# Fast-path threshold of the GAT layers, and where the sync queue waits for the edge scatters before the attention loads

A Trainium2 kernel in raw Bass, reviewed for correctness before it was run.

## The reference

~~~python
import numpy as np
import jax
import jax.numpy as jnp
def _softmax(x, axis=-1):
    return jax.nn.softmax(x, axis=axis)
def _gelu(x):
    return jax.nn.gelu(x, approximate=True)
def _silu(x):
    return jax.nn.silu(x)
def _sigmoid(x):
    return jax.nn.sigmoid(x)
def _layernorm(x, axis=-1, eps=1e-05):
    m = jnp.mean(x, axis=axis, keepdims=True)
    v = jnp.var(x, axis=axis, keepdims=True)
    return (x - m) / jnp.sqrt(v + eps)
def _scatter_add(tgt, idx, src, axis=0):
    return tgt.at[idx].add(src)
def _segment_sum(src, seg, n):
    return jax.ops.segment_sum(src, seg, n)
kernel_name = 'mk_gnn_resnorm_d2_gnn_r32_467bbf'
def setup_inputs(seed: int=0):
    np.random.seed(seed)
    _w = jnp.asarray
    def _rec_inputs():
        import jax
        import jax.numpy as jnp
        _gk = jax.random.key(seed)
        x = -0.0001006 + 1 * jax.random.normal(jax.random.fold_in(_gk, 1), (3125, 96), jnp.float32)
        src = jax.random.randint(jax.random.fold_in(_gk, 2), (100000,), 0, 3125, jnp.int32)
        dst = jnp.minimum((3125 * jax.random.uniform(jax.random.fold_in(_gk, 3), (100000,)) ** 2.0).astype(jnp.int32), 99999)
        _o = jnp.argsort(dst, stable=True)
        src = src[_o]
        dst = dst[_o]
        return (x, src, dst)
    x, src, dst = _rec_inputs()
    def _L0_gnn_setup():
        import jax, jax.numpy as jnp
        import numpy as np
        N_NODES = 50000
        N_EDGES = 25000
        D_MODEL = 96
        HEADS = 4
        key = jax.random.key(seed)
        ks = jax.random.split(key, 6)
        scale = 1.0 / np.sqrt(D_MODEL)
        return {'embeds': jax.random.normal(ks[0], (N_NODES, D_MODEL), dtype=jnp.float32), 'qW': jax.random.normal(ks[1], (D_MODEL, D_MODEL), dtype=jnp.float32) * scale, 'kW': jax.random.normal(ks[2], (D_MODEL, D_MODEL), dtype=jnp.float32) * scale, 'vW': jax.random.normal(ks[3], (D_MODEL, D_MODEL), dtype=jnp.float32) * scale, 'rows': jax.random.randint(ks[4], (N_EDGES,), 0, N_NODES, dtype=jnp.int32), 'cols': jax.random.randint(ks[5], (N_EDGES,), 0, N_NODES, dtype=jnp.int32)}
    _L0_gnn_all = _L0_gnn_setup()
    _L0_gnn_in = {k: v for k, v in _L0_gnn_all.items() if k in ('qW', 'kW', 'vW')}
    del _L0_gnn_all
    def _L1_gnn_setup():
        import jax, jax.numpy as jnp
        import numpy as np
        N_NODES = 50000
        N_EDGES = 25000
        DIM = 96
        HEADS = 4
        LAYERS = 3
        NEG_SLOPE = 0.2
        def _gat_layer(x, src, dst, W, a_src, a_dst, b):
            N = x.shape[0]
            H, C = a_src.shape
            h = (x @ W).reshape(N, H, C)
            alpha_s = jnp.einsum('nhc,hc->nh', h, a_src)
            alpha_d = jnp.einsum('nhc,hc->nh', h, a_dst)
            e = jax.nn.leaky_relu(alpha_s[src] + alpha_d[dst], NEG_SLOPE)
            m = jax.ops.segment_max(e, dst, num_segments=N)
            m = jnp.where(jnp.isfinite(m), m, 0.0)
            ex = jnp.exp(e - m[dst])
            den = jax.ops.segment_sum(ex, dst, num_segments=N)
            alpha = ex / (den[dst] + 1e-16)
            msg = h[src] * alpha[:, :, None]
            out = jax.ops.segment_sum(msg, dst, num_segments=N)
            return out.reshape(N, H * C) + b
        key = jax.random.key(seed)
        ks = jax.random.split(key, 6)
        C = DIM // HEADS
        x = jax.random.normal(ks[0], (N_NODES, DIM), dtype=jnp.float32)
        edge_index = jax.random.randint(ks[1], (2, N_EDGES), 0, N_NODES, dtype=jnp.int32)
        W = jax.random.normal(ks[2], (LAYERS, DIM, DIM), dtype=jnp.float32) * (1.0 / np.sqrt(DIM))
        att_src = jax.random.normal(ks[3], (LAYERS, HEADS, C), dtype=jnp.float32) * (1.0 / np.sqrt(C))
        att_dst = jax.random.normal(ks[4], (LAYERS, HEADS, C), dtype=jnp.float32) * (1.0 / np.sqrt(C))
        bias = jnp.zeros((LAYERS, DIM), dtype=jnp.float32)
        return {'x': x, 'edge_index': edge_index, 'W': W, 'att_src': att_src, 'att_dst': att_dst, 'bias': bias}
    _L1_gnn_all = _L1_gnn_setup()
    _L1_gnn_in = {k: v for k, v in _L1_gnn_all.items() if k in ('W', 'att_src', 'att_dst', 'bias')}
    del _L1_gnn_all
    return {'x': x, 'src': src, 'dst': dst, 'L0_gnn_qW': _L0_gnn_in['qW'], 'L0_gnn_kW': _L0_gnn_in['kW'], 'L0_gnn_vW': _L0_gnn_in['vW'], 'L1_gnn_W': _L1_gnn_in['W'], 'L1_gnn_att_src': _L1_gnn_in['att_src'], 'L1_gnn_att_dst': _L1_gnn_in['att_dst'], 'L1_gnn_bias': _L1_gnn_in['bias']}
def reference(x, src, dst, L0_gnn_qW, L0_gnn_kW, L0_gnn_vW, L1_gnn_W, L1_gnn_att_src, L1_gnn_att_dst, L1_gnn_bias):
    import jax
    import jax.numpy as jnp
    def _L0_gnn_ref(embeds, qW, kW, vW, rows, cols):
        import jax, jax.numpy as jnp
        import numpy as np
        N_NODES = 50000
        N_EDGES = 25000
        D_MODEL = 96
        HEADS = 4
        nvar, d = embeds.shape
        dh = d // HEADS
        e = rows.shape[0]
        q = (embeds[rows] @ qW).reshape(e, HEADS, dh)
        k = (embeds[cols] @ kW).reshape(e, HEADS, dh)
        v = (embeds[cols] @ vW).reshape(e, HEADS, dh)
        scores = jnp.clip(jnp.einsum('ehd,ehd->eh', q, k), -10.0, 10.0)
        exp_s = jnp.exp(scores)
        norms = jax.ops.segment_sum(exp_s, rows, num_segments=nvar)[rows]
        w = exp_s / (norms + 1e-08)
        res = jax.ops.segment_sum(w[:, :, None] * v, rows, num_segments=nvar).reshape(nvar, d)
        return embeds + res
    def _L1_gnn_ref(x, edge_index, W, att_src, att_dst, bias):
        import jax, jax.numpy as jnp
        import numpy as np
        N_NODES = 50000
        N_EDGES = 25000
        DIM = 96
        HEADS = 4
        LAYERS = 3
        NEG_SLOPE = 0.2
        def _gat_layer(x, src, dst, W, a_src, a_dst, b):
            N = x.shape[0]
            H, C = a_src.shape
            h = (x @ W).reshape(N, H, C)
            alpha_s = jnp.einsum('nhc,hc->nh', h, a_src)
            alpha_d = jnp.einsum('nhc,hc->nh', h, a_dst)
            e = jax.nn.leaky_relu(alpha_s[src] + alpha_d[dst], NEG_SLOPE)
            m = jax.ops.segment_max(e, dst, num_segments=N)
            m = jnp.where(jnp.isfinite(m), m, 0.0)
            ex = jnp.exp(e - m[dst])
            den = jax.ops.segment_sum(ex, dst, num_segments=N)
            alpha = ex / (den[dst] + 1e-16)
            msg = h[src] * alpha[:, :, None]
            out = jax.ops.segment_sum(msg, dst, num_segments=N)
            return out.reshape(N, H * C) + b
        src = edge_index[0]
        dst = edge_index[1]
        for l in range(W.shape[0]):
            x = jax.nn.relu(_gat_layer(x, src, dst, W[l], att_src[l], att_dst[l], bias[l]))
        return x
    edge_index = jnp.stack([src, dst])
    x = _layernorm(x + _L0_gnn_ref(x, L0_gnn_qW, L0_gnn_kW, L0_gnn_vW, src, dst), axis=-1)
    x = _layernorm(x + _L1_gnn_ref(x, edge_index, L1_gnn_W, L1_gnn_att_src, L1_gnn_att_dst, L1_gnn_bias), axis=-1)
    return x
_drawn_inputs = setup_inputs
def setup_inputs(seed=0):
    import zlib
    import numpy as np
    out = dict(_drawn_inputs(seed))
    spreads = {'L1_gnn_bias': (0.0, 0.1)}
    factors = {}
    for name, (base, spread) in spreads.items():
        noise = np.random.default_rng([zlib.crc32(name.encode()), seed]).standard_normal(out[name].shape)
        drawn = base * np.exp(spread * noise) if base else spread * noise
        out[name] = jnp.asarray(drawn.astype(out[name].dtype))
    for name, factor in factors.items():
        out[name] = (out[name] * factor).astype(out[name].dtype)
    return out
~~~

## The kernel before

This version passed the check below.

Parts that the change does not touch are left out, as marked.

~~~python
from contextlib import ExitStack
import concourse.bass as bass
from concourse import mybir
F32 = mybir.dt.float32
BF16 = mybir.dt.bfloat16
I32 = mybir.dt.int32
U32 = mybir.dt.uint32
U16 = mybir.dt.uint16
ALU = mybir.AluOpType
ACT = mybir.ActivationFunctionType
AX_X = mybir.AxisListType.X
RMAX = bass.bass_isa.ReduceOp.max
P = 128
HEADS = 4
HS = 32
PLANES = 4
RING = 5
BIG = 1.0e30
LAYERS = 3
SPREAD = 7.0
COUNT = 256.0
OWN = 7
CLIPPED = 3
SKEW = 6
E_HI = 22026.465794806718
def build(nc, x, src, dst, q_w, k_w, v_w, gat_w, att_src, att_dst, gat_b, out):
    N, D = x.shape
    E = src.shape[0]
    DH = D // HEADS
    NB = -(-N // P)
    NR = NB * P
    FB = 5
    FC = FB * P
    NFC = NB // FB
    CH = 448
    NCH = -(-N // CH)
    NC = NCH * CH
    TAIL = N - (NB - 1) * P
    EP = 125
    ET = E // EP
    SET = 4
    SETS = ET // SET
    EARLY = 16
    EARLY_SETS = EARLY * sum(range(PLANES)) // SET
    INTO = [SETS - EARLY_SETS + EARLY * (PLANES - 1 - q) for q in range(PLANES)]
    CELLS = NR * NR
    HC = HEADS * HS + 2 * HEADS
    STEPS = NB // FB * NB
    AW = 400
    NA = NR // AW
    UR = 10
    ZN = CELLS // P // NR
    assert EP * ET == E and SETS % 4 == 0 and EARLY_SETS % 4 == 0 and SET == PLANES and sum(INTO) == ET and NB % RING == 0 and CELLS + EP < 2 ** 24
    with ExitStack() as ctx:
        def sb(name, shape, dt, span=ctx):
            return span.enter_context(nc.sbuf_tensor(name, shape, dt))
        def stage():
            return ExitStack()
        def psum(name, shape):
            return ctx.enter_context(nc.psum_tensor(name, shape, F32))
        def sem(name):
            return ctx.enter_context(nc.semaphore(name))
        plane = [nc.dram_tensor(f"plane{i}", (CELLS + P, 1), U16).ap() for i in range(PLANES)]
        plane_v = [a[0:CELLS, :].rearrange("(b p f) o -> b p (f o)", p=P, f=NR) for a in plane]
        counts = nc.dram_tensor("counts", (NR, NR), F32).ap()
        parts_q = nc.dram_tensor("parts_q", (P, 2, HEADS, NR), BF16).ap()
        parts_k = nc.dram_tensor("parts_k", (P, 2, HEADS, NR), BF16).ap()
        ROWS_Q, ROWS_K = ((0, 0, 1, 1), (0, 2, 1, 2)), ((0, 1, 0, 1), (2, 0, 2, 1))
        counts16 = nc.dram_tensor("counts16", (NR, NR), BF16).ap()
        ident = sb("ident", [P, P], F32)
        ident16 = sb("ident16", [P, P], BF16)
        den_sel = sb("den_sel", [P, P], F32)
        ones = sb("ones", [P, P], F32)
        zero16 = sb("zero16", [P, 512], BF16)
        feat_x1 = sb("feat_x1", [P, 2 * NR], F32)
        featT = feat_x1[:, 0:NR]
        x1 = feat_x1[:, NR:].rearrange("p (b f) -> p b f", f=P)
        outT = sb("outT", [P, NR], F32)
        total = outT[:, 0:NB * HEADS * (DH + 1)].rearrange("p (b h f) -> p b h f", h=HEADS, f=DH + 1)
        v_sb = sb("v_sb", [P, NB, P], F32)
        h_sb = v_sb
        sums0 = v_sb
        square = outT[:, 0:NB * D].rearrange("p (b f) -> p b f", f=D)
        w_gat = sb("w_gat", [P, P], F32)
        w_gatT = sb("w_gatT", [P, P], F32)
        att_blk = sb("att_blk", [P, 2 * HEADS], F32)
        bias = sb("bias", [P, 1], F32)
        bias_row = sb("bias_row", [P, D], F32)
        eps = sb("eps", [P, 1], F32)
        w_cat = sb("w_cat", [P, HC], F32)
        wad = sb("wad", [P, HEADS, P], F32)
        logit = sb("logit", [P, NB, 2 * HEADS], F32)
        stat = sb("stat", [P, 4, NB], F32)
        step_max = sb("step_max", [P, RING], F32)
        extreme = sb("extreme", [P, 2 * HEADS + 1], F32)
        extremes = sb("extremes", [P, 2 * HEADS + 1], F32)
        spread = sb("spread", [P, HEADS + 2], F32)
        rden = sb("rden", [P, NB, HEADS], F32)
        minus10 = sb("minus10", [P, 1], F32)
        plus10 = sb("plus10", [P, 1], F32)
        route_f = sb("route_f", [1, 3], F32)
        route = sb("route", [1, 3], I32)
        early = ctx.enter_context(stage())
        x_sb = sb("x_sb", [P, NB, D], F32, early)
        with stage() as span:
            w_pad = sb("w_pad", [P, 3, P], F32, span)
            zeros = sb("zeros", [P, NR], U16, span)
            lower = sb("lower", [EP, EP], BF16, span)
            dump_i = sb("dump_i", [EP, 1], I32, span)
            dump = sb("dump", [EP, 1], F32, span)
            src_sb = sb("src_sb", [EP, ET], I32, span)
            dst_sb = sb("dst_sb", [EP, ET], I32, span)
            key = sb("key", [EP, ET], F32, span)
            keyd = sb("keyd", [EP, ET], F32, span)
            diag = sb("diag", [EP, 2, SET * EP], F32, span)
            same = sb("same", [EP, 2, SET * EP], BF16, span)
            earlier = sb("earlier", [EP, 2, SET * EP], BF16, span)
            n_earlier = sb("n_earlier", [EP, 2, SET], F32, span)
            kfirst = sb("kfirst", [EP, 2, SET], F32, span)
            cell = sb("cell", [EP, 4, SET], U32, span)
            addend = sb("addend", [EP, 4, SET], U16, span)
            piece = sb("piece", [P, 2, 3, NR], BF16, span)
            rest = sb("rest", [P, 2, AW], F32, span)
        with stage() as span:
            pl_in = sb("pl_in", [P, RING, PLANES, FC], U16, span)
            v_in = sb("v_in", [P, RING, P], F32, span)
            k_in = sb("k_in", [P, RING, 2, HEADS, P], BF16, span)
            q_first = sb("q_first", [P, HEADS, NR], BF16, span)[:]
            q_second = feat_x1[:].bitcast(BF16).rearrange("p (h n) -> p h n", h=HEADS)
            cnt = sb("cnt", [P, RING, FC], F32, span)
            cnt16 = sb("cnt16", [P, RING, FC], BF16, span)
            cntT = sb("cntT", [P, FB, RING * P], BF16, span)
            wts = sb("wts", [P, UR, FC], F32, span)
        early.close()
        with stage() as span:
            g_hold = sb("g_hold", [P, NB * P], F32, span)
            h_in = sb("h_in", [P, RING, P], F32, span)
            c_in = sb("c_in", [P, RING, CH], F32, span)
            as_in = sb("as_in", [P, RING, HEADS], F32, span)
            g_wts = sb("g_wts", [P, RING, HEADS * CH], F32, span)
            g_num = sb("g_num", [P, CH], F32, span)
            g_den = sb("g_den", [P, CH], F32, span)
            absent = sb("absent", [P, CH], F32, span)
            r_pl = sb("r_pl", [P, PLANES, FC], U16, span)
            r_cnt = sb("r_cnt", [P, FC], F32, span)
            r_out = sb("r_out", [P, FC], F32, span)
            run_max = sb("run_max", [P, HEADS * CH], F32, span)[:]
            all_max = sb("all_max", [P, HEADS * CH], F32, span)[:]
            m_row = sb("m_row", [P, HEADS * CH], F32, span)[:]
        with stage() as span:
            room = sb("room", [P, NB * HEADS * 2 * (DH + 1)], F32, span)
            terms = room[:].rearrange("p (a f) -> p a f", f=2 * (DH + 1))
            sums = room[:, 0:FB * 500].rearrange("p (d f) -> p d f", d=FB)
            x_next = room[:, 0:NB * P].rearrange("p (b f) -> p b f", f=P)
            y_sb = room[:, 0:NB * D].rearrange("p (b f) -> p b f", f=D)
            parts = sb("parts", [P, NB * HEADS, 3, 2 * (DH + 1)], BF16, span)
            neg_as = sb("neg_as", [P, NB, HEADS], F32, span)
            scale_s = sb("scale_s", [P, NB, HEADS, 2], F32, span)
            scale_d = sb("scale_d", [P, 2, NB, HEADS], F32, span)
            ad_row = sb("ad_row", [P, HEADS, NR], F32, span)
            c16 = sb("c16", [P, RING, FC], BF16, span)
            chosen = sb("chosen", [P, UR, FC], BF16, span)
        acc = psum("acc", [P, 8, 512])
        psS = acc[:, 0:4]
        psO = acc[:, 4]
        psP = acc[:, 5:7]
        psK = [acc[:, 4], acc[:, 7]]
        psD = acc[:, 7]
        psU = [acc[:, 0:2, 0:FC // 2], acc[:, 2:4, 0:FC // 2]]
        psV = acc[:, 4:8:2, 0:FC // 2]
        psT = acc[:, 5].bitcast(BF16)
        G4 = [(m, g, min(4, NB - g)) for m, g in enumerate(range(0, NB, 4))]
        G3 = [(m, g, min(3, NB - g)) for m, g in enumerate(range(0, NB, 3))]
        LPREP = 2 + 2 * len(G3)
        MAXOPS = 1 + NB * (1 + HEADS)
        s_init = sem("s_init")
        s_pool0 = sem("s_pool0")
        s_edges = sem("s_edges")
        s_x = sem("s_x")
        s_zero = [[sem(f"s_zero{i}{u}") for u in "ab"] for i in range(PLANES)]
        s_chain = sem("s_chain")
        s_diag = sem("s_diag")
        s_key = sem("s_key")
        s_keyrow = sem("s_keyrow")
        s_dup = sem("s_dup")
        s_cell = sem("s_cell")
        s_same = sem("s_same")
        s_landed = sem("s_landed")
        s_scat = [sem(f"s_scat{i}") for i in range(PLANES)]
        s_pm = sem("s_pm")
        s_pe = sem("s_pe")
        s_plane = [sem(f"s_plane{i}") for i in range(RING)]
        s_kv = [sem(f"s_kv{i}") for i in range(RING)]
        s_pair = sem("s_pair")
        s_cnt = sem("s_cnt")
        s_qc = sem("s_qc")
        s_qk = sem("s_qk")
        s_exp = sem("s_exp")
        s_clip = sem("s_clip")
        s_w = sem("s_w")
        s_wlast = sem("s_wlast")
        s_pv = sem("s_pv")
        s_tr = sem("s_tr")
        s_trev = sem("s_trev")
        s_store = sem("s_store")
        s_rsum, s_rpl, s_rop, s_rtr, s_rev, s_rst = (sem(n) for n in ("s_rsum", "s_rpl", "s_rop", "s_rtr", "s_rev", "s_rst"))
        s_proj = sem("s_proj")
        s_first = sem("s_first")
        s_second = sem("s_second")
        s_rest = sem("s_rest")
        s_piece = sem("s_piece")
        s_parts = sem("s_parts")
        s_read = sem("s_read")
        s_c16 = sem("s_c16")
        s_tot = sem("s_tot")
        s_num = sem("s_num")
        s_den = sem("s_den")
        s_res = sem("s_res")
        s_ep = sem("s_ep")
        s_b1 = sem("s_b1")
        s_b1e = sem("s_b1e")
        s_x1 = sem("s_x1")
        s_b2 = sem("s_b2")
        s_b2e = sem("s_b2e")
        s_lw = sem("s_lw")
        s_lp = sem("s_lp")
        s_lpe = sem("s_lpe")
        s_wad = sem("s_wad")
        s_ad = sem("s_ad")
        s_c = [sem(f"s_c{i}") for i in range(RING)]
        s_rm = sem("s_rm")
        s_amax = sem("s_amax")
        s_m = sem("s_m")
        s_z = sem("s_z")
        s_zm = sem("s_zm")
        s_ez = sem("s_ez")
        s_gw = sem("s_gw")
        s_gpv = sem("s_gpv")
        s_relu = sem("s_relu")
        s_layer = sem("s_layer")
        s_f = sem("s_f")
        s_fe = sem("s_fe")
        s_var = sem("s_var")
        s_std = sem("s_std")
        s_lay = sem("s_lay")
        s_lay2 = sem("s_lay2")
        s_own = sem("s_own")
        s_route = sem("s_route")
        s_ext = sem("s_ext")
        s_ar = sem("s_ar")
        s_sc = sem("s_sc")
        s_sce = sem("s_sce")
        s_term = sem("s_term")
        s_part = sem("s_part")
        s_low = sem("s_low")
        s_adr = sem("s_adr")
        s_adre = sem("s_adre")
        s_fc = [sem(f"s_fc{i}") for i in range(RING)]
        s_chosen = sem("s_chosen")
        s_sign = sem("s_sign")
        s_chlast = sem("s_chlast")
        s_head = sem("s_head")
        s_fsum = sem("s_fsum")
        s_comb = sem("s_comb")
        s_xn = sem("s_xn")
        s_xt = sem("s_xt")
        s_xte = sem("s_xte")
        s_stand = sem("s_stand")
        s_fin = sem("s_fin")
        s_out = sem("s_out")
        def heads(ap):
            return ap.rearrange("p (h c) -> p h c", h=HEADS)
        def stand(eng):
            eng.sem_inc(s_stand, 1)
        def one(ap):
            return ap.rearrange("p b f -> p (b f)")
        block = ctx.enter_context(nc.Block())
        @block.sync
        def _(sp):
            sp.dma_start(src_sb[:], src.rearrange("(p t) -> p t", p=EP)).then_inc(s_edges, 16)
            sp.dma_start(dst_sb[:], dst.rearrange("(p t) -> p t", p=EP)).then_inc(s_edges, 16)
            sp.wait_ge(s_init, 1)
            sp.dma_start(x_sb[:, 0:NB - 1, :], x[0:(NB - 1) * P, :].rearrange("(b p) d -> p b d", p=P)).then_inc(s_x, 16)
            sp.dma_start(x_sb[0:TAIL, NB - 1, :], x[(NB - 1) * P:N, :]).then_inc(s_x, 16)
            for j, w in enumerate((q_w, k_w, v_w)):
                sp.dma_start(heads(w_pad[0:D, j, :])[:, :, 0:DH], heads(w)).then_inc(s_x, 16)
            for i in range(PLANES):
                flat = plane[i][0:CELLS, :].rearrange("(p a f) o -> p a (f o)", p=P, a=ZN)
                for u in range(2):
                    sp.dma_start(flat[:, u, :], zeros[:]).then_inc(s_zero[i][u], 16)
                with sp.Fori(1, ZN // 2) as k:
                    for u in range(2):
                        sp.wait_ge(s_zero[i][u], 16 * k)
                        sp.dma_start(one(flat[:, bass.ds(2 * k + u, 1), :]), zeros[:]).then_inc(s_zero[i][u], 16)
                for a in range(ZN // 2 * 2, ZN):
                    sp.wait_ge(s_zero[i][a % 2], 16 * (a // 2))
                    sp.dma_start(flat[:, a, :], zeros[:]).then_inc(s_zero[i][a % 2], 16)
            for t, (rows_of, dest) in enumerate(((ROWS_Q, parts_q), (ROWS_K, parts_k))):
                sp.wait_ge(s_piece, (t + 1) * NA)
                for k in range(2):
                    for g in range(4):
                        for h in range(HEADS):
                            sp.dma_start(dest[g * HS:(g + 1) * HS, k, h, :], piece[h * HS:(h + 1) * HS, t, rows_of[k][g], :]
                                         ).then_inc(s_parts, 16)
            sp.wait_ge(s_parts, 16 * 64)
            for i in range(PLANES):
                sp.wait_ge(s_scat[i], 16 * INTO[i])
            sp.dma_start(q_first, parts_q[:, 0, :, :]).then_inc(s_qc, 16)
            sp.dma_start(q_second, parts_q[:, 1, :, :]).then_inc(s_qc, 16)
            with sp.Fori(0, NFC) as c:
                with sp.Fori(0, NB // RING) as i:
                    for j in range(RING):
                        n = c * NB + i * RING + j
                        blk = i * RING + j
                        sp.wait_ge(s_qk, HEADS * (n + 1))
                        sp.dma_start(k_in[:, j].rearrange("p k h f -> p (k h) f"),
                                     parts_k.rearrange("p k h n -> p (k h) n")[:, :, bass.ds(blk * P, P)]).then_inc(s_kv[j], 16)
                        sp.wait_ge(s_pv, HEADS * (n + 1))
                        sp.dma_start(v_in[:, j, :], one(v_sb[:, bass.ds(blk, 1), :])).then_inc(s_kv[j], 16)
                        sp.wait_ge(s_cnt, n + 1)
                        for q in range(PLANES):
                            sp.dma_start(pl_in[:, j, q, :],
                                         plane_v[q][bass.ds(blk, 1), :, bass.ds(c * FC, FC)].rearrange("b p f -> p (b f)")
                                         ).then_inc(s_plane[j], 16)
            sp.wait_ge(s_store, 16 * (STEPS // RING) + 16)
            with sp.Fori(0, LAYERS) as l:
                sp.wait_ge(s_b2e, len(G4))
                sp.wait_ge(s_layer, l + 1)
                for h in range(HEADS):
                    rows = slice(HS * h, HS * h + DH)
                    sp.dma_start(heads(w_gat[rows, :])[:, :, 0:DH],
                                 gat_w[bass.ds(l, 1), DH * h:DH * h + DH, :].rearrange("l k (h c) -> k (l h) c", h=HEADS)
                                 ).then_inc(s_lw, 16)
                    sp.dma_start(att_blk[rows, h:h + 1],
                                 att_src[bass.ds(l, 1), h:h + 1, :].rearrange("l h c -> c (l h)")).then_inc(s_lw, 16)
                    sp.dma_start(att_blk[rows, HEADS + h:HEADS + h + 1],
                                 att_dst[bass.ds(l, 1), h:h + 1, :].rearrange("l h c -> c (l h)")).then_inc(s_lw, 16)
                    sp.dma_start(bias[rows, :],
                                 gat_b[bass.ds(l, 1), DH * h:DH * h + DH].rearrange("l c -> c l")).then_inc(s_lw, 16)
                sp.dma_start(bias_row[:], gat_b[bass.ds(l, 1), :].partition_broadcast(P).rearrange("p l c -> p (l c)")).then_inc(s_lw, 16)
                sp.wait_ge(s_route, l + 1)
                stand(sp)
                general = sp.value_load(route[0:1, 0:1], min_val=0, max_val=1)
                g = sp.value_load(route[0:1, 1:2], min_val=0, max_val=LAYERS)
                f = sp.value_load(route[0:1, 2:3], min_val=0, max_val=LAYERS)
                with sp.If(general == 1):
                    sp.wait_ge(s_adre, (l + 1) * (NR // AW) * HEADS + HEADS)
                    stand(sp)
                    with sp.Fori(0, NFC) as c:
                        with sp.Fori(0, NB) as b:
                            sp.wait_ge(s_rsum, g * STEPS + c * NB + b + 1)
                            for q in range(PLANES):
                                sp.dma_start(r_pl[:, q, :],
                                             plane_v[q][bass.ds(b, 1), :, bass.ds(c * FC, FC)].rearrange("b p f -> p (b f)")
                                             ).then_inc(s_rpl, 16)
                    sp.wait_ge(s_rst, 16 * (g + 1) * STEPS + 16)
                    stand(sp)
                    counts_v = counts.rearrange("(b p) f -> b p f", p=P)
                    def load(c, blk, j):
                        sp.dma_start(c_in[:, j, :], counts_v[bass.ds(blk, 1), :, bass.ds(c * CH, CH)]
                                     .rearrange("b p f -> p (b f)")).then_inc(s_c[j], 16)
                        sp.dma_start(h_in[:, j, :], one(h_sb[:, bass.ds(blk, 1), :])).then_inc(s_c[j], 16)
                        sp.dma_start(as_in[:, j, :], one(logit[:, bass.ds(blk, 1), 0:HEADS])).then_inc(s_c[j], 16)
                    with sp.Fori(0, NCH) as c:
                        t = g * NCH + c
                        sp.wait_ge(s_gpv, t * NB + RING)
                        for j in range(RING):
                            load(c, j, j)
                        with sp.Fori(1, NB // RING) as i:
                            for j in range(RING):
                                sp.wait_ge(s_rm, t * MAXOPS + 1 + (1 + HEADS) * (i * RING + j - RING + 1))
                                load(c, i * RING + j, j)
                        sp.wait_ge(s_rm, (t + 1) * MAXOPS)
                        stand(sp)
                        with sp.Fori(0, NB // RING) as i:
                            for j in range(RING):
                                sp.wait_ge(s_gpv, t * NB + i * RING + j + 1)
                                load(c, i * RING + j, j)
                with sp.Else():
                    counts16_v = counts16.rearrange("(b p) f -> b p f", p=P)
                    with sp.Fori(0, NFC) as c:
                        with sp.Fori(0, NFC) as i:
                            for j in range(RING):
                                n = (f * NFC + c) * NB + i * RING + j
                                sp.wait_ge(s_head, HEADS * n + HEADS)
                                sp.dma_start(c16[:, j, :], counts16_v[bass.ds(i * RING + j, 1), :, bass.ds(c * FC, FC)]
                                             .rearrange("b p f -> p (b f)")).then_inc(s_fc[j], 16)
            sp.wait_ge(s_fin, 1)
            sp.dma_start(out[0:(NB - 1) * P, :].rearrange("(b p) d -> p b d", p=P), y_sb[:, 0:NB - 1, :]).then_inc(s_out, 16)
            sp.dma_start(out[(NB - 1) * P:N, :], y_sb[0:TAIL, NB - 1, :]).then_inc(s_out, 16)
            sp.wait_ge(s_out, 32)
        @block.gpsimd
        def _(pool):
            nc.gpsimd.memset(ones[:], 1.0).then_inc(s_pool0, 1)
            nc.gpsimd.memset(den_sel[:], 0.0).then_inc(s_pool0, 1)
            pool.wait_ge(s_pool0, 2)
            nc.gpsimd.affine_select(out=ident[:], in_=ones[:], compare_op=ALU.is_equal, fill=0.0, base=0,
                                    pattern=[[-1, P]], channel_multiplier=1).then_inc(s_pool0, 1)
            nc.gpsimd.affine_select(out=heads(den_sel[:]), in_=heads(den_sel[:]), compare_op=ALU.not_equal, fill=1.0,
                                    base=-DH, pattern=[[-HS, HEADS], [0, HS]], channel_multiplier=1).then_inc(s_pool0, 1)
            nc.gpsimd.affine_select(out=lower[:], in_=ones[0:EP, 0:EP], compare_op=ALU.is_gt, fill=0.0, base=0,
                                    pattern=[[-1, EP]], channel_multiplier=1).then_inc(s_pool0, 1)
            nc.gpsimd.affine_select(out=ident16[:], in_=ones[:], compare_op=ALU.is_equal, fill=0.0, base=0,
                                    pattern=[[-1, P]], channel_multiplier=1).then_inc(s_pool0, 1)
            nc.gpsimd.iota(dump_i[:], [[0, 1]], base=CELLS, channel_multiplier=1).then_inc(s_pool0, 1)
            pool.sem_inc(s_amax, 1)
            pool.sem_inc(s_comb, 1)
            def scatter_set(g, slot, into):
                pool.wait_ge(s_cell, g + 1)
                for k, (q, before) in enumerate(into):
                    if not isinstance(before, int) or before > 0:
                        pool.wait_ge(s_scat[q], 16 * before)
                    stand(pool)
                    nc.gpsimd.indirect_dma_start(plane[q], bass.IndirectOffsetOnAxis(cell[:, slot, k:k + 1], 0),
                                                 addend[:, slot, k:k + 1], None, compute_op=ALU.add).then_inc(s_scat[q], 16)
                pool.sem_inc(s_landed, 1)
            def cleared(q):
                for u in range(2):
                    pool.wait_ge(s_zero[q][u], 16 * ((ZN + 1 - u) // 2))
            pool.sem_inc(s_landed, 3)
            order = [q for planes in range(1, PLANES) for r in range(EARLY) for q in range(planes)]
            for g in range(EARLY_SETS):
                into = []
                for t in range(g * SET, (g + 1) * SET):
                    q, before = order[t], order[:t].count(order[t])
                    if before == 0:
                        cleared(q)
                    into.append((q, before))
                scatter_set(g, g % 4, into)
            cleared(PLANES - 1)
            scatter_set(EARLY_SETS, 0, [(q, INTO[q] - (SETS - EARLY_SETS)) for q in range(PLANES)])
            for g in range(1, 4):
                scatter_set(EARLY_SETS + g, g, [(q, INTO[q] - (SETS - EARLY_SETS) + g) for q in range(PLANES)])
            with pool.Fori(EARLY_SETS // 4 + 1, SETS // 4) as i:
                for slot in range(4):
                    g = i * 4 + slot
                    scatter_set(g, slot, [(q, g + (INTO[q] - SETS)) for q in range(PLANES)])
            with pool.Fori(0, STEPS // RING) as i:
                for j in range(RING):
                    n = i * RING + j
                    for h in range(CLIPPED):
                        pool.wait_ge(s_cnt, n + 1 + RING)
                        pool.wait_ge(s_exp, n * HEADS + h + 1)
                        stand(pool)
                        w = wts[:, (j * HEADS + h) % UR, :]
                        nc.gpsimd.tensor_tensor(w, w, cnt[:, j, :], ALU.mult).then_inc(s_w, 1)
            with pool.Fori(0, LAYERS) as l:
                pool.wait_ge(s_ext, l + 1)
                stand(pool)
                nc.gpsimd.partition_all_reduce(extremes[:], extreme[:], P, RMAX).then_inc(s_ar, 1)
                pool.wait_ge(s_route, l + 1)
                stand(pool)
                general = pool.value_load(route[0:1, 0:1], min_val=0, max_val=1)
                g = pool.value_load(route[0:1, 1:2], min_val=0, max_val=LAYERS)
                f = pool.value_load(route[0:1, 2:3], min_val=0, max_val=LAYERS)
                with pool.If(general == 1):
                    with pool.Fori(0, NCH) as c:
                        pool.wait_ge(s_rm, (g * NCH + c + 1) * MAXOPS)
                        stand(pool)
                        nc.gpsimd.partition_all_reduce(all_max, run_max, P, RMAX).then_inc(s_amax, 1)
                with pool.Else():
                    W = DH + 1
                    s4 = sums[:, :, 0:HEADS * 4 * W].rearrange("p d (h f) -> p d h f", h=HEADS)
                    both, low = s4[:, :, :, 0:2 * W], s4[:, :, :, W:2 * W]
                    def mask(t, i, j):
                        n = (t * (NB // RING) + i) * RING + j
                        pool.wait_ge(s_sign, 2 * n + 2)
                        pool.wait_ge(s_fc[j], 16 * (t * (NB // RING) + i + 1))
                        stand(pool)
                        o = chosen[:, (j * HEADS + HEADS - 1) % UR, :]
                        nc.gpsimd.tensor_tensor(o, o, c16[:, j, :], ALU.mult).then_inc(s_chlast, 1)
                    def combine(c, k):
                        t = f * NFC + c
                        if k == 0:
                            pool.wait_ge(s_fsum, (t + 1) * FB + 1)
                        else:
                            pool.wait_ge(s_comb, 4 * t + k + 1)
                        stand(pool)
                        if k == 0:
                            last = nc.gpsimd.tensor_tensor(both, both, s4[:, :, :, 2 * W:4 * W], ALU.add)
                        elif k == 1:
                            last = nc.gpsimd.tensor_tensor(
                                low, sums[:, :, HEADS * 4 * W:HEADS * 5 * W].rearrange("p d (h f) -> p d h f", h=HEADS),
                                low, ALU.subtract)
                        elif k == 2:
                            for b in range(2):
                                v = s4[:, :, :, b * W:(b + 1) * W]
                                last = nc.gpsimd.tensor_tensor(v, v, scale_d[:, b, bass.ds(c * FB, FB), :].unsqueeze(3)
                                                               .to_broadcast([P, FB, HEADS, W]), ALU.mult)
                        else:
                            last = nc.gpsimd.tensor_tensor(total[:, bass.ds(c * FB, FB), :, :], s4[:, :, :, 0:W], low, ALU.add)
                        last.then_inc(s_comb, 1)
                    def chunk(c, before):
                        t = f * NFC + c
                        for j in range(RING):
                            mask(t, 0, j)
                            if before and j >= 1:
                                combine(c - 1, j - 1)
                        with pool.Fori(1, NB // RING) as i:
                            for j in range(RING):
                                mask(t, i, j)
                    chunk(0, False)
                    with pool.Fori(1, NFC) as c:
                        chunk(c, True)
                    for k in range(4):
                        combine(NFC - 1, k)
        @block.tensor
        def _(pe):
            pe.sem_inc(s_pv, HEADS * RING)
            pe.sem_inc(s_tr, RING)
            pe.sem_inc(s_rtr, 1)
            pe.sem_inc(s_gpv, RING)
            pe.sem_inc(s_keyrow, 2)
            pe.sem_inc(s_head, HEADS * RING)
            pe.sem_inc(s_qk, HEADS * RING)
            pe.wait_ge(s_x, 80)
            pe.wait_ge(s_pool0, 7)
            m = 0
            def bank(m):
                if m >= 2:
                    pe.wait_ge(s_pe, m - 1)
                return psP[:, m % 2, :]
# ... lines 523 to 623 left out
            with pe.Fori(0, LAYERS) as l:
# ... lines 625 to 680 left out
                with pe.Else():
# ... lines 682 to 684 left out
                    W = DH + 1
# ... lines 686 to 918 left out
        def _(dve):
# ... lines 920 to 962 left out
            NDUP = 8
# ... lines 964 to 1003 left out
            def pair(n, k, j, q):
                if q == 0:
                    dve.wait_ge(s_plane[j], 16 * PLANES * (k + 1))
                nc.vector.tensor_tensor(pl_in[:, j, q, :], pl_in[:, j, q, :], pl_in[:, j, q + 1, :], ALU.add).then_inc(s_pair, 1)
            def count(n, j):
# ... lines 1009 to 1077 left out
            with dve.Fori(0, LAYERS) as l:
# ... lines 1079 to 1090 left out
                nc.vector.tensor_tensor(spread[:, 0:HEADS], extremes[:, 0:HEADS], extremes[:, HEADS:2 * HEADS], ALU.add).then_inc(s_lay, 1)
                nc.vector.tensor_scalar(spread[:, HEADS:HEADS + 1], extremes[:, 2 * HEADS:2 * HEADS + 1], SPREAD / COUNT, None,
                                        ALU.mult).then_inc(s_lay, 1)
                dve.wait_ge(s_lay, 6 * l + 4)
                nc.vector.tensor_reduce(spread[:, HEADS + 1:HEADS + 2], spread[:, 0:HEADS + 1], AX_X, ALU.max).then_inc(s_lay, 1)
                dve.wait_ge(s_lay, 6 * l + 5)
                nc.vector.tensor_scalar(route_f[:, 0:1], spread[0:1, HEADS + 1:HEADS + 2], SPREAD, None, ALU.is_gt).then_inc(s_lay, 1)
                dve.wait_ge(s_lay, 6 * l + 6)
                nc.vector.tensor_copy(route[:], route_f[:]).then_inc(s_route, 1)
# ... lines 1100 to 1109 left out
                with dve.If(general == 1):
                    with dve.Fori(0, NFC) as c:
                        with dve.Fori(0, NB) as b:
                            m = g * STEPS + c * NB + b
                            dve.wait_ge(s_rpl, 16 * PLANES * (m + 1))
                            dve.wait_ge(s_rtr, m + 1)
                            nc.vector.tensor_tensor(r_pl[:, 0, :], r_pl[:, 0, :], r_pl[:, 1, :], ALU.add).then_inc(s_rop, 1)
# ... lines 1117 to 1164 left out
                with dve.Else():
                    W = DH + 1
# ... lines 1167 to 1226 left out
_INS = ["x", "src", "dst", "L0_gnn_qW", "L0_gnn_kW", "L0_gnn_vW", "L1_gnn_W", "L1_gnn_att_src", "L1_gnn_att_dst", "L1_gnn_bias"]
def kernel(**inputs):
# ... lines 1229 to 1234 left out
    for name in _INS:
        a = _np.ascontiguousarray(inputs[name])
        arrays[f"in_{name}_dram"] = a
        args.append(nc.dram_tensor(f"in_{name}_dram", a.shape, _mybir.dt.from_np(a.dtype), kind="ExternalInput").ap())
    x = inputs["x"]
    args.append(nc.dram_tensor("out_0_dram", x.shape, _mybir.dt.float32, kind="ExternalOutput").ap())
# ... lines 1241 to 1244 left out
~~~

## The change

The edge counts are scattered into four DRAM planes, and the sync queue used to wait for all of those scatters before it loaded anything for the first attention layer. The new version loads the query halves and the first key and value blocks without that wait. It waits for each plane's scatters only in front of the load that reads that plane, so the loads hide behind the tail of the scatters. The threshold `SPREAD` rises from 7 to 60, so that the GAT layers take the factored bf16-count path for a wider range of logits instead of the general path.

~~~diff
--- before.py
+++ after.py
@@ -16,9 +16,9 @@
 PLANES = 4
 RING = 5
 BIG = 1.0e30
 LAYERS = 3
-SPREAD = 7.0
+SPREAD = 60.0
 COUNT = 256.0
 OWN = 7
 CLIPPED = 3
 SKEW = 6
@@ -302,10 +302,8 @@
                         for h in range(HEADS):
                             sp.dma_start(dest[g * HS:(g + 1) * HS, k, h, :], piece[h * HS:(h + 1) * HS, t, rows_of[k][g], :]
                                          ).then_inc(s_parts, 16)
             sp.wait_ge(s_parts, 16 * 64)
-            for i in range(PLANES):
-                sp.wait_ge(s_scat[i], 16 * INTO[i])
             sp.dma_start(q_first, parts_q[:, 0, :, :]).then_inc(s_qc, 16)
             sp.dma_start(q_second, parts_q[:, 1, :, :]).then_inc(s_qc, 16)
             with sp.Fori(0, NFC) as c:
                 with sp.Fori(0, NB // RING) as i:
@@ -318,8 +316,9 @@
                         sp.wait_ge(s_pv, HEADS * (n + 1))
                         sp.dma_start(v_in[:, j, :], one(v_sb[:, bass.ds(blk, 1), :])).then_inc(s_kv[j], 16)
                         sp.wait_ge(s_cnt, n + 1)
                         for q in range(PLANES):
+                            sp.wait_ge(s_scat[q], 16 * INTO[q])
                             sp.dma_start(pl_in[:, j, q, :],
                                          plane_v[q][bass.ds(blk, 1), :, bass.ds(c * FC, FC)].rearrange("b p f -> p (b f)")
                                          ).then_inc(s_plane[j], 16)
             sp.wait_ge(s_store, 16 * (STEPS // RING) + 16)
~~~

## The check

The check is the build for the chip, then a run in the instruction-level simulator with its race detector on. The run must end, and the outputs must be finite and agree with the reference within bounds. The ways it can end:

A. it passes
B. a data race: two accesses to the same memory (SBUF, PSUM or DRAM) that nothing orders, a PSUM bank conflict among them
C. a semaphore race: a wait that different increments can meet, or an increment or clear that is not ordered with a wait and can change what the wait sees
D. deadlock or hang: instructions wait on each other for ever, whether the build finds the cycle, the simulator stops, or the run times out
E. NaN or inf turns up in an output or on the way
F. wrong values: finite, but they differ from the reference by more than the check allows
G. a read of memory that was never written or still holds another tile's data, or an access out of bounds
H. the build refuses the kernel: no space, an operand or instruction that the hardware rules do not allow, or a check of the builder such as low-precision accumulation
I. the chip stops the program with an error

## The review, before the run

**Plane contents.** The scatters write DRAM `plane[q]` and the `pl_in` loads read it. `sp.wait_ge(s_scat[q], 16 * INTO[q])` still stands before every plane load. INTO is [224, 208, 192, 176], which sums to 800 = ET, and each scatter adds 16. The semaphores only grow, so repeating the wait over 125 steps is harmless. Safe, with no new deadlock.

**What else the old wait protected.** The first two `with stage() as span` blocks both open above `x_sb`, so the second stage reuses the first stage's bytes. The old wait therefore also protected the scatter operands. Per-partition offsets from the common base, to within alignment padding:

- First stage: `w_pad` 0–1536, `zeros` to 7936, `lower` and the dump tiles to about 8.2K, `src_sb` to `keyd` to about 21.0K, `diag` to about 25.0K, `same` to about 27.0K, `earlier` to about 29.0K. Then `n_earlier`, `kfirst`, `cell` (64 bytes near 29.1K), `addend` (32 bytes near 29.2K), `piece` to about 67.6K, `rest` to about 70.8K.
- Second stage: `pl_in` 0–25600, `v_in` 25600–28160, `k_in` 28160–38400, `q_first` 38400–64000, `cnt` from 64000.

**`q_first`.** It lies wholly inside `piece`. The last readers of `piece` are the 64 parts DMAs, closed by `sp.wait_ge(s_parts, 16 * 64)`. Safe.

**`k_in[:, 0]`.** It spans 28160–30208, which covers all of `cell` and `addend`. Even 128-byte padding per tensor leaves them inside. At n = 0 the only wait before this load is `sp.wait_ge(s_qk, HEADS * (n + 1))`, which needs 4. PE gives 20 at its start with `pe.sem_inc(s_qk, HEADS * RING)`, so nothing holds the load back.

The Pool queue's `indirect_dma_start` reads `cell[:, slot, k:k + 1]` and `addend[:, slot, k:k + 1]` until its `s_scat` increment lands. The sync queue now first waits on `s_scat` several instructions after it has issued the `k_in` load.

**A possible indirect order.** `s_piece` and `s_parts` are the last earlier gates, after `s_init` and the `s_zero` waits. If the pieces are made before or among the edge sets, most of the 200 sets are still to come. Even if they are made after the last set, slot reuse is governed by `s_landed`. That is raised when a set is issued and starts with three free increments, so it never covers the final sets' completion. The Trainium skill's DMA page says that only the full completion increment shows a transfer has landed; no such wait precedes this write.

**`v_in[:, 0]`.** Bytes 25600–26112 lie inside `same`, which belongs to duplicate detection. The `s_pv` wait is met the same way, by the initial 20. It is a second candidate if edge sets are still being processed. Later `k_in` and `v_in` slots come after step 0's plane waits and are ordered.

**`q_second`.** It overwrites `feat_x1`, including `featT`. Its order against the projections should follow from `s_piece`, but the omitted lines leave the value projection unproven.

**Consequence.** The key load can write over indices and addends of a scatter in flight. That could also give wild indices or wrong counts, but the unordered overlap comes first for a race detector.

**SPREAD.** The count test stays exact: `SPREAD / COUNT` is 60/256, so the route still flips above a count of 256. Layer-normed features with these weights suggest logits of only a few units, and exponentials up to e^60 fit fp32. The subtraction in `combine` loses some digits, but its terms are count-weighted neighbours only. The branch counters `g` and `f` are run-time values. This is a small risk of wrong values.

**Least trusted.** The `k_in[:, 0]` load at step 0, against the `cell` and `addend` reads of the scatters.

Chances: A 8%, B 80%, C 1%, D 1%, E 1%, F 4%, G 4%, H 0.5%, I 0.5%.

Forecast: B.

## The result

The version read memory that it had not written, or went out of bounds.

~~~text
RuntimeError: Attempt to read data for sbuf tensor cell (id: 48) accessed memory that's potentially conflicting with
  - k_in (line 56, 
~~~

## The repair

A later version passed the same check. Against the failing version:

~~~diff
--- before.py
+++ after.py
@@ -97,42 +97,42 @@
         spread = sb("spread", [P, HEADS + 2], F32)
         rden = sb("rden", [P, NB, HEADS], F32)
         minus10 = sb("minus10", [P, 1], F32)
         plus10 = sb("plus10", [P, 1], F32)
         route_f = sb("route_f", [1, 3], F32)
         route = sb("route", [1, 3], I32)
         early = ctx.enter_context(stage())
         x_sb = sb("x_sb", [P, NB, D], F32, early)
         with stage() as span:
+            piece = sb("piece", [P, 2, 3, NR], BF16, span)
             w_pad = sb("w_pad", [P, 3, P], F32, span)
             zeros = sb("zeros", [P, NR], U16, span)
             lower = sb("lower", [EP, EP], BF16, span)
             dump_i = sb("dump_i", [EP, 1], I32, span)
             dump = sb("dump", [EP, 1], F32, span)
             src_sb = sb("src_sb", [EP, ET], I32, span)
             dst_sb = sb("dst_sb", [EP, ET], I32, span)
             key = sb("key", [EP, ET], F32, span)
             keyd = sb("keyd", [EP, ET], F32, span)
             diag = sb("diag", [EP, 2, SET * EP], F32, span)
             same = sb("same", [EP, 2, SET * EP], BF16, span)
             earlier = sb("earlier", [EP, 2, SET * EP], BF16, span)
             n_earlier = sb("n_earlier", [EP, 2, SET], F32, span)
             kfirst = sb("kfirst", [EP, 2, SET], F32, span)
             cell = sb("cell", [EP, 4, SET], U32, span)
             addend = sb("addend", [EP, 4, SET], U16, span)
-            piece = sb("piece", [P, 2, 3, NR], BF16, span)
             rest = sb("rest", [P, 2, AW], F32, span)
         with stage() as span:
-            pl_in = sb("pl_in", [P, RING, PLANES, FC], U16, span)
+            q_first = sb("q_first", [P, HEADS, NR], BF16, span)[:]
+            q_second = feat_x1[:].bitcast(BF16).rearrange("p (h n) -> p h n", h=HEADS)
             v_in = sb("v_in", [P, RING, P], F32, span)
             k_in = sb("k_in", [P, RING, 2, HEADS, P], BF16, span)
-            q_first = sb("q_first", [P, HEADS, NR], BF16, span)[:]
-            q_second = feat_x1[:].bitcast(BF16).rearrange("p (h n) -> p h n", h=HEADS)
+            pl_in = sb("pl_in", [P, RING, PLANES, FC], U16, span)
             cnt = sb("cnt", [P, RING, FC], F32, span)
             cnt16 = sb("cnt16", [P, RING, FC], BF16, span)
             cntT = sb("cntT", [P, FB, RING * P], BF16, span)
             wts = sb("wts", [P, UR, FC], F32, span)
         early.close()
         with stage() as span:
             g_hold = sb("g_hold", [P, NB * P], F32, span)
             h_in = sb("h_in", [P, RING, P], F32, span)
             c_in = sb("c_in", [P, RING, CH], F32, span)
~~~

## Which parts matter

Each of these was run through the same check:

- only the part of the repair at lines 106 to 106 (from `w_pad = sb("w_pad", [P, 3, P], F32, span)`) of the failing version: was refused by the build ("ValueError: Tensor name 'piece' already used (TensorDebugInfo(tensor_name='piece', format='NHCW', shape=VecI64([128, 2, 3, 3200]))) /   line 1241, in kernel: build(nc, *args) /   line 123, in build: piece = sb("piece", [P, 2, 3, NR], BF16, span)")

## Why

**The fault.** The change removed the block `for i in range(PLANES): sp.wait_ge(s_scat[i], 16 * INTO[i])` that stood before the attention loads, and put each wait in front of a `pl_in` load. That still protects the DRAM planes. It no longer protects the SBUF bytes that the first loads write.

The preparation tiles and the attention tiles are declared in two `with stage() as span` blocks, one after the other. The second block reuses the first block's addresses. With NR = 3200 and FC = 640, in bytes per partition from the common base and ignoring padding:

- First block: `w_pad` 1536, `zeros` 6400, `lower` 250, two dump words 8, four edge arrays 12800, `diag` 4000, `same` 2000, `earlier` 2000, `n_earlier` and `kfirst` 64. `cell` therefore takes about 29058–29122, and `addend` the next 32 bytes.
- Second block: `pl_in` 0–25600, `v_in` to 28160, `k_in` to 38400. Slot 0 of `k_in` is 28160–30208, so it covers all of `cell` and `addend`.

**The order of events.** The sync queue passes `sp.wait_ge(s_parts, 16 * 64)` and starts both query loads. At step 0 it meets `sp.wait_ge(s_qk, HEADS * (n + 1))`, which asks for 4. PE has already given 20 with `pe.sem_inc(s_qk, HEADS * RING)`, so the key load goes out at once.

The first `s_scat` wait comes later in the same step. The scatters still take their offsets from `cell[:, slot, k:k + 1]`. That is the only read of `cell` in the printed lines, and the tool names this pair: a read of `cell` against memory that conflicts with `k_in`.

**The repair.** It reorders declarations and leaves every semaphore as it was.

- `piece` moves to the front and now fills 0–38400. `cell` and `addend` move to about 67.5K.
- `q_first` (25600) moves to the front of the second block, into the place of `pl_in`, which has the same size. `v_in` (2560) and `k_in` (10240) follow at the offsets they had before. The three sum to 38400, exactly the size of `piece`.
- The attention loads that run before any `s_scat` wait thus write only bytes of `piece`, or `feat_x1` for `q_second`. The last printed readers of `piece` are the 64 parts transfers, which `sp.wait_ge(s_parts, 16 * 64)` closes.
- `pl_in` now starts at 38400. Slot 0 lies on `w_pad` and `zeros`. Its first load waits for plane 0's scatters, and the last of those were issued after every plane's zeroing was awaited. The readers of `w_pad` are in the left-out lines. Slots 1 to 4 are loaded after step 0 has waited for all four planes.
- `cnt` takes 64000–76800 and now covers `cell` and `addend`. It should be filled only from loaded plane counts, hence after the scatters; its write is in the left-out lines.

This is a cure: the early writes and the scatter operands no longer share bytes. Moving `piece` and exchanging `q_first` with `pl_in` belong together: by the offsets, with `piece` moved alone `q_first` would lie on `w_pad`, `zeros`, the edge arrays and `diag`, and with the exchange alone `k_in` would still lie on `cell`. Neither half was run. The `q_second` line only changes place, since it is a view of `feat_x1`.

`SPREAD = 60.0` and the later waits remain in the version that passed, so neither needed to be undone.

**The run of a part.** Adding the new `piece` line alone was refused because the name was already in use. It says nothing about the layout.

**Not settled.** The evidence does not show which scatter set made the refused read, or whether it was already in flight when the key load wrote. `v_in` slot 0 lay on `same` and might have been reported next; the repair leaves `v_in` at its offset and moves `same` away from it. Restoring the old waits while keeping the new threshold is not run.

## On a chip

It could do harm on a chip: key bytes can land on scatter offsets and addends that are still needed, so increments could go to wrong addresses with wrong amounts, depending on timing. This rests on the overlap and waits in the code, and on the Trainium skill's page on DMA, by which only the full completion increment shows that a transfer has finished. No chip run is shown.

## The review in hindsight

The review found the cause before the run. The deciding step was to ask what else the removed wait had protected, and then to compute offsets in both stages until "`k_in[:, 0]`" came out on "all of `cell` and `addend`". It also checked that the `s_qk` wait at step 0 is met by PE's opening increment, so nothing else held the load back.

It chose another letter, B, where the result is G. The step was: "the unordered overlap comes first for a race detector". That assumed the race detector would speak before the simulator's check on who owns the bytes. `cell` and `k_in` are two tensors placed on the same memory. Here a read of the earlier one was refused as a read of memory that conflicts with the later one. Two unordered accesses to one tensor would have pointed to B; two tensors from successive stages made G at least a strong rival, and it was given 4%.

## What to carry to other kernels

When a wait is moved later to let loads start early, list every byte range that those loads write and every earlier tensor whose storage those ranges reuse. A wait on a DMA that reads SBUF also protects the operands of that DMA, not only its destination. Where stages overlay each other, place the tiles that are written early on storage whose last reader and last writer are already awaited, and check the sizes: here 25600 + 2560 + 10240 fits 38400 exactly. In this simulator such an overlay was reported as a read of conflicting memory.
